# A change to a kernel

A Trainium2 kernel in Tile for eight cores. Each change is traced through the code before it is run; then its result is given, and at the end why.

## The inputs

From the reference program:

~~~python
kernel_name = 'mk_macaron_d1_jaxref_r8_d07b52'
~~~

The reference program's inputs, by name, type and shape, before any split over the cores:

~~~text
L0_attn_x: bfloat16 [4, 1024, 128]
L0_attn_w_qkv: bfloat16 [128, 384]
L0_attn_w_proj: bfloat16 [128, 128]
L0_ffn_router_w: bfloat16 [128, 14]
L0_ffn_rms_w: bfloat16 [14, 128]
L0_ffn_w1: bfloat16 [14, 128, 256]
L0_ffn_w2: bfloat16 [14, 256, 128]
L0_ffn_rms_w_s: bfloat16 [2, 128]
L0_ffn_w1_s: bfloat16 [2, 128, 256]
L0_ffn_w2_s: bfloat16 [2, 256, 128]
~~~

## The kernel

This version passes the check below.

~~~python
import math
import ml_dtypes
import numpy as np
import concourse.bass as bass
from concourse import mybir
from concourse.libnrt import PhysicalAddress, get_dma_mask_from_physical, logical_to_physical_core_id
F32 = mybir.dt.float32
BF16 = mybir.dt.bfloat16
U32 = mybir.dt.uint32
ACT = mybir.ActivationFunctionType
ALU = mybir.AluOpType
AX = mybir.AxisListType
EPS = 1e-5
RMS_EPS = 1.1920929e-07
GATE_EPS = 1e-9
NODE = 128
CHIP = 8
H, DH = 16, 8
FAR = -1024.0
EXP_RANGE = 82.0
SHIFT = -3.0
SCALE = DH ** -0.5
def input_shard_spec():
    return {"L0_attn_x": (("core_a", "core_b"), None, None)}
def _bf(a):
    return np.asarray(a, np.float32).astype(ml_dtypes.bfloat16)
def _split3(v):
    v = np.asarray(v, np.float64)
    hi = _bf(v).astype(np.float64)
    mid = _bf(v - hi).astype(np.float64)
    lo = _bf(v - hi - mid).astype(np.float64)
    return hi, mid, lo
def _tables():
    plain = np.array([2.0 ** (-0.5 * (i + 1)) for i in range(H)])
    hi, mid, lo = _split3(plain / SCALE)
    kc = np.zeros((2, 128, 8, 2, 64), np.float32)
    qc = np.zeros((2, 128, 512), np.float32)
    mk = np.zeros((2, 128, 64), np.float32)
    sc = np.zeros((128, 8), np.float32)
    tk = np.zeros((2, 1024), np.float32)
    tq = np.zeros((2, 128, 4), np.float32)
    u = np.arange(512)
    for par in range(2):
        tok_own = 2 * u + par
        tok_peer = 2 * u + 1 - par
        for r in range(4):
            for s, tok in enumerate((tok_own, tok_peer)):
                t2 = tok.reshape(8, 64)
                for j in range(3):
                    kc[par, 32 * r + 8 + j, :, s, :] = 8 * (t2 // 8)
                    kc[par, 32 * r + 11 + j, :, s, :] = t2 % 8
                for j in range(16):
                    kc[par, 32 * r + 16 + j, :, s, :] = (t2 % 128) // 8 == j
            qc[par, 32 * r + 14] = 8 * (tok_own // 8) + 4
            qc[par, 32 * r + 15] = 1
            for j in range(16):
                qc[par, 32 * r + 16 + j] = np.where(j > (tok_own % 128) // 8, FAR, 0.0)
        w = np.arange(64)
        ktok = np.concatenate([2 * w + par, 2 * w + 1 - par])
        qtok = 2 * w + par
        mk[par] = (ktok[:, None] <= qtok[None, :])
        tk[par] = np.stack([tok_own.reshape(8, 64), tok_peer.reshape(8, 64)], 1).reshape(-1)
        tq[par] = tok_own.reshape(4, 128).T
    for g in range(4):
        for r in range(4):
            h = 4 * g + r
            for j in range(2):
                sc[32 * r + 8 + 3 * j, g] = hi[h]
                sc[32 * r + 9 + 3 * j, g] = mid[h]
                sc[32 * r + 10 + 3 * j, g] = lo[h]
            sc[32 * r + 14, 4 + g] = -hi[h]
            sc[32 * r + 15, 4 + g] = SHIFT / SCALE
    kc = kc.reshape(2, 128, 1024)
    qc = qc[:, :, None, :] + sc[None, :, 0:4, None]
    lim = ((EXP_RANGE - 6.0 * plain) / (SCALE * 128 * 1.03)) ** 2
    gt = np.zeros((128, 130), np.float32)
    gt[:, 0:128] = np.kron(np.eye(16), np.ones((8, 8)))
    gt[:, 128] = np.repeat(lim ** 8, 8)
    gt[:, 129] = 1.0
    return kc, qc, mk, sc, tk, tq, gt, plain
def kernel(tc, ins, outs):
    nc = tc.nc
    x_in = ins["L0_attn_x"]
    out = outs[0]
    kc_np, qc_np, mk_np, sc_np, tk_np, tq_np, gt_np, slopes = _tables()
    kc_d = nc.inline_tensor(_bf(kc_np), name="kc_tab")
    qc_d = nc.inline_tensor(_bf(qc_np), name="qc_tab")
    mk_d = nc.inline_tensor(_bf(mk_np), name="mk_tab")
    idf_d = nc.inline_tensor(np.eye(128, dtype=np.float32), name="idf_tab")
    idb_d = nc.inline_tensor(_bf(np.eye(128)), name="idb_tab")
    sc_d = nc.inline_tensor(sc_np, name="sc_tab")
    tk_d = nc.inline_tensor(tk_np, name="tk_tab")
    tq_d = nc.inline_tensor(tq_np, name="tq_tab")
    gt_d = nc.inline_tensor(gt_np, name="gt_tab")
    misc_np = np.zeros((128, 24), np.float32)
    misc_np[:, 0:14] = np.arange(14)[None, :]
    misc_d = nc.inline_tensor(misc_np, name="misc_tab")
    parv = nc.vector.partition_id() % 2
    with (
        tc.sbuf_pool(name="const", bufs=1) as cp,
        tc.sbuf_pool(name="big", bufs=1) as bp,
        tc.sbuf_pool(name="work", bufs=2) as wp,
        tc.sbuf_pool(name="abuf", bufs=14) as ap_,
        tc.sbuf_pool(name="gbuf", bufs=4) as gp_,
        tc.sbuf_pool(name="pbuf", bufs=10) as pp_,
        tc.psum_pool(name="ps", bufs=1) as ps,
    ):
        class Bank:
            def __init__(self, tag, offset, bufs):
                self.kw = dict(tag=tag, offset=offset, bufs=bufs)
            def tile(self, shape, dtype, name):
                return ps.tile(shape, dtype, name=name, **self.kw)
        pz = Bank("z", 0, 2)
        pS = Bank("S", 0, 3)
        pSa = [Bank("S%d" % i, 4096 * i, 1) for i in range(3)]
        pye = Bank("ye", 8192, 2)
        pacc = Bank("acc", 12288, 1)
        pm = Bank("m", 14336, 1)
        xall = bp.tile([128, 4, 2, 128], BF16, name="xall")
        nc.sync.dma_start(xall[:], x_in[0].rearrange("(t p two) d -> p t two d", two=2, p=128))
        rms_b = cp.tile([16, 128], BF16, name="rms_b")
        nc.scalar.dma_start(rms_b[0:2, :], ins["L0_ffn_rms_w_s"][:])
        w1 = bp.tile([128, 16, 256], BF16, name="w1")
        w2 = bp.tile([128, 16, 2, 128], BF16, name="w2")
        nc.sync.dma_start(w1[:, 0:2], ins["L0_ffn_w1_s"][:].rearrange("e d f -> d e f"))
        nc.scalar.dma_start(rms_b[2:16, :], ins["L0_ffn_rms_w"][:])
        idb = cp.tile([128, 128], BF16, name="idb")
        nc.scalar.dma_start(idb[:], idb_d[:])
        nc.sync.dma_start(w1[:, 2:6], ins["L0_ffn_w1"][0:4].rearrange("e d f -> d e f"))
        idf = cp.tile([128, 128], F32, name="idf")
        nc.scalar.dma_start(idf[:], idf_d[:])
        rw_b = cp.tile([128, 14], BF16, name="rw_b")
        nc.scalar.dma_start(rw_b[:], ins["L0_ffn_router_w"][:])
        misc = cp.tile([128, 24], F32, name="misc")
        nc.scalar.dma_start(misc[:], misc_d[:])
        tl = cp.tile([128, 8], F32, name="tl")
        nc.vector.memset(tl[:], 0.0)
        nc.scalar.activation(tl[:], tl[:], ACT.Silu)
        warm = cp.tile([128, 512], BF16, name="warm")
        nc.vector.memset(warm[:], 0.0)
        half = cp.tile([128, 2], F32, name="half")
        nc.gpsimd.memset(half[:], -0.5)
        vaug = bp.tile([128, 8, 16, 32], BF16, name="vaug")
        nc.gpsimd.memset(vaug[:], 1.0)
        obuf = bp.tile([128, 4, 4, 2, 128], BF16, name="obuf")
        nc.vector.memset(obuf[:], 0.0)
        xt = bp.tile([128, 4, 128], BF16, name="xt")
        for a, b in ((4, 10), (10, 14)):
            nc.sync.dma_start(w1[:, 2 + a:2 + b], ins["L0_ffn_w1"][a:b].rearrange("e d f -> d e f"))
        nc.scalar.dma_start(w2[:, 0:2], ins["L0_ffn_w2_s"][:].rearrange("e (p c) d -> p e c d", c=2))
        for a, b in ((0, 4), (4, 10), (10, 14)):
            nc.sync.dma_start(w2[:, 2 + a:2 + b], ins["L0_ffn_w2"][a:b].rearrange("e (p c) d -> p e c d", c=2))
        par = nc.sync.partition_id() % 2
        wqkv = bp.tile([128, 3, 4, 4, 8], BF16, name="wqkv")
        nc.sync.dma_start(wqkv[:], ins["L0_attn_w_qkv"][:].rearrange("d (t g r k) -> d t g r k", t=3, g=4, r=4))
        qc = bp.tile([128, 4, 512], BF16, name="qc")
        nc.sync.dma_start(qc[:], qc_d[:][bass.ds(par, 1)].squeeze(0))
        kc = bp.tile([128, 2, 512], BF16, name="kc")
        nc.sync.dma_start(kc[:], kc_d[:].rearrange("two p (s n) -> two p s n", s=2)[bass.ds(par, 1)].squeeze(0))
        sc = cp.tile([128, 8], F32, name="sc")
        nc.sync.dma_start(sc[:], sc_d[:])
        gtab = cp.tile([128, 130], F32, name="gtab")
        nc.sync.dma_start(gtab[:], gt_d[:])
        mk = cp.tile([128, 64], BF16, name="mk")
        nc.sync.dma_start(mk[:], mk_d[:][bass.ds(par, 1)].squeeze(0))
        wpj = bp.tile([128, 128], BF16, name="wpj")
        nc.sync.dma_start(wpj[:], ins["L0_attn_w_proj"][:])
        def warmup(n):
            for _ in range(n):
                wz = pz.tile([128, 2, 512], F32, name="wz")
                nc.tensor.matmul(wz[:, 0], warm[:, 0:128], warm[:], start=True, stop=True)
        rmsT = cp.tile([128, 16], F32, name="rmsT")
        w1s = bp.tile([128, 16, 256], BF16, name="w1s")
        wqa = bp.tile([128, 2, 4, 4, 32], BF16, name="wqa")
        hown = bp.tile([128, 2, 256], BF16, name="hown")
        hpeer = bp.tile([128, 2, 256], BF16, name="hpeer")
        kaug = bp.tile([128, 4, 2, 512], BF16, name="kaug")
        qaug = bp.tile([128, 4, 512], BF16, name="qaug")
        x1 = bp.tile([128, 4, 128], F32, name="x1")
        x2 = bp.tile([128, 4, 128], F32, name="x2")
        def prep_w1(e, eng):
            eng.tensor_scalar(w1s[:, e], w1[:, e], rmsT[:, e:e + 1], None, ALU.mult)
        def ln_stats(src, n):
            mv = wp.tile([128, n, 2], F32, name="mv%d" % n)
            st = wp.tile([128, n, 6], F32, name="st%d" % n)
            for t in range(n):
                nc.vector.bn_stats(st[:, t], src[:, t])
            for t in range(n):
                nc.vector.bn_aggr(mv[:, t], st[:, t])
            return mv
        class Pre:
            pass
        def g_norm(p, src, n):
            mv = ln_stats(src, n)
            ab = wp.tile([128, 2, n], F32, name="ab%d" % n)
            nc.vector.tensor_scalar(ab[:, 1], mv[:, :, 1], 1.0 + RMS_EPS, RMS_EPS * EPS, ALU.mult, ALU.add)
            pw = wp.tile([128, 2, n], F32, name="pw%d" % n)
            nc.gpsimd.tensor_tensor(pw[:, 1], ab[:, 1], half[:, 0:n], ALU.pow)
            nc.vector.tensor_scalar(ab[:, 0], mv[:, :, 1], EPS, None, ALU.add)
            nc.gpsimd.tensor_tensor(pw[:, 0], ab[:, 0], half[:, 0:n], ALU.pow)
            yield
            xs = wp.tile([128, n, 128], F32, name="xs%d" % n)
            for t in range(n):
                nc.vector.tensor_scalar(xs[:, t], src[:, t], mv[:, t, 0:1], pw[:, 1, t:t + 1], ALU.subtract, ALU.mult)
            yield
            tp = pm.tile([128, n, 128], F32, name="tp%d" % n)
            for t in range(n):
                nc.tensor.transpose(tp[:, t], xs[:, t], idf[:])
            h16 = wp.tile([128, 128 * n], BF16, name="h16")
            p.h16 = h16[:]
            tpf = tp[:].rearrange("p t n -> p (t n)")
            nc.vector.tensor_copy(h16[:], tpf)
            p.lo = wp.tile([128, 128 * n], BF16, name="lo%d" % n)
            nc.vector.tensor_tensor(p.lo[:], tpf, h16[:], ALU.subtract)
            yield
            p.n = n
            p.hi = h16
            p.ir = wp.tile([128, n], F32, name="ir%d" % n)
            nc.vector.tensor_tensor(p.ir[:], pw[:, 0], ab[:, 1], ALU.mult)
            nc.vector.tensor_tensor(p.ir[:], p.ir[:], pw[:, 1], ALU.mult)
        def g_gates(p):
            n = p.n
            W = lambda shape, dt, name: wp.tile(shape, dt, name="%s_%d" % (name, n))
            lp = pm.tile([128, n, 14], F32, name="lp%d" % n)
            for t in range(n):
                nc.tensor.matmul(lp[:, t], p.hi[:, 128 * t:128 * t + 128], rw_b[:], start=True, stop=False)
                nc.tensor.matmul(lp[:, t], p.lo[:, 128 * t:128 * t + 128], rw_b[:], start=False, stop=True)
            lg = W([128, n, 14], F32, "lg")
            nc.vector.tensor_tensor(lg[:], lp[:], p.ir[:].unsqueeze(2).to_broadcast([128, n, 14]), ALU.mult)
            m8 = W([128, n, 8], F32, "m8")
            i8 = W([128, n, 8], U32, "i8")
            for t in range(n):
                nc.vector.max(m8[:, t], lg[:, t])
            ee = W([128, n, 2, 14], F32, "ee")
            d = W([128, n, 14], F32, "d")
            nc.vector.tensor_tensor(d[:], lg[:], m8[:, :, 0:1].to_broadcast([128, n, 14]), ALU.subtract)
            for t in range(n):
                nc.vector.max_index(i8[:, t], m8[:, t], lg[:, t])
            yield
            th = W([128, n, 14], F32, "th")
            nc.scalar.activation(th[:], d[:], ACT.Tanh, scale=0.5)
            idx = W([128, n, 2], F32, "idx")
            nc.vector.tensor_copy(idx[:], i8[:, :, 0:2])
            io = misc[:, 0:14].unsqueeze(1).to_broadcast([128, n, 14])
            o1 = W([128, n, 14], F32, "o1")
            o2 = W([128, n, 14], F32, "o2")
            nc.vector.tensor_tensor(o1[:], io, idx[:, :, 0:1].to_broadcast([128, n, 14]), ALU.is_equal)
            nc.vector.tensor_tensor(o2[:], io, idx[:, :, 1:2].to_broadcast([128, n, 14]), ALU.is_equal)
            yield
            nc.vector.tensor_scalar(th[:], th[:], -1.0, 1.0, ALU.mult, ALU.add)
            nc.vector.tensor_tensor(o1[:], o1[:], o2[:], ALU.add)
            rc = W([128, n, 14], F32, "rc")
            nc.vector.reciprocal(rc[:], th[:])
            nc.vector.tensor_scalar(ee[:, :, 0], rc[:], 2.0, -1.0, ALU.mult, ALU.add)
            nc.vector.tensor_tensor(ee[:, :, 1], ee[:, :, 0], o1[:], ALU.mult)
            yield
            sm = W([128, n, 2], F32, "sm")
            nc.vector.tensor_reduce(sm[:], ee[:], AX.X, ALU.add)
            dn = W([128, n], F32, "dn")
            nc.vector.scalar_tensor_tensor(dn[:], sm[:, :, 0], GATE_EPS, sm[:, :, 1], ALU.mult, ALU.add)
            nc.vector.reciprocal(dn[:], dn[:])
            p.gt = W([128, n, 16], F32, "gt")
            nc.vector.memset(p.gt[:, :, 0:2], 0.5)
            nc.vector.scalar_tensor_tensor(p.gt[:, :, 2:16], ee[:, :, 1], 0.5, dn[:].unsqueeze(2).to_broadcast([128, n, 14]), ALU.mult, ALU.mult)
        def run(*gens):
            for g in gens:
                for _ in g:
                    pass
        def u_z(k, h16):
            z = pz.tile([128, 2, 2, 256], F32, name="z")
            for e in range(2):
                for c in range(2):
                    nc.tensor.matmul(z[:, e, c], w1s[:, 2 * k + e, c::2], h16, start=True, stop=True)
            a = ap_.tile([128, 2, 2, 256], BF16, name="a")
            nc.scalar.activation(a[:], z[:], ACT.Silu)
            return a
        def u_ye(k, a):
            ye = pye.tile([128, 2, 2, 128], F32, name="ye")
            for t in range(2):
                for e in range(2):
                    for c in range(2):
                        nc.tensor.matmul(
                            ye[:, t, e], a[:, e, c, 128 * t:128 * t + 128], w2[:, 2 * k + e, c],
                            start=(t == 0 and e == 0 and c == 0), stop=(c == 1), skip_group_check=True,
                        )
            return ye
        class Ffn:
            def __init__(self, s, y, xin, dst, pooled):
                self.s, self.y, self.xin, self.dst, self.pooled = s, y, xin, dst, pooled
                self.late = []
                self.first = s == 0
                self.c = xin if not pooled else None
                self.acc = None
            def prod(self, k, ye, gt):
                gv = gt[:, :, 2 * k:2 * k + 2].unsqueeze(3).to_broadcast([128, 2, 2, 128])
                if k in self.pooled:
                    pr = gp_.tile([128, 2, 2, 128], F32, name="prf")
                    nc.vector.tensor_tensor(pr[:], ye[:], gv, ALU.mult)
                    if self.acc is None:
                        self.acc = pr
                    else:
                        nc.gpsimd.tensor_tensor(self.acc[:], self.acc[:], pr[:], ALU.add)
                    if k == self.pooled[-1]:
                        self.c = wp.tile([128, 2, 128], F32, name="cpool")
                        nc.gpsimd.tensor_tensor(self.c[:], self.acc[:, :, 0], self.xin, ALU.add)
                        nc.gpsimd.tensor_tensor(self.c[:], self.c[:], self.acc[:, :, 1], ALU.add)
                else:
                    pr = gp_.tile([128, 2, 2, 128], BF16, name="prb")
                    nc.vector.tensor_tensor(pr[:], ye[:], gv, ALU.mult)
                    self.late.append((k, pr))
            def accum(self):
                for k, pr in self.late:
                    for e in range(2):
                        nc.tensor.matmul(self.y, idb[:], pr[:, :, e], start=self.first, stop=True, skip_group_check=True)
                        self.first = False
                self.late = []
            def fold(self):
                self.accum()
                nc.vector.tensor_tensor(self.dst, self.y, self.c if not self.pooled else self.c[:], ALU.add)
        def g_attn_h(s):
            mv = ln_stats(x1[:, 2 * s:2 * s + 2], 2)
            va = wp.tile([128, 2], F32, name="va")
            nc.vector.tensor_scalar(va[:], mv[:, :, 1], EPS, None, ALU.add)
            rs = wp.tile([128, 2], F32, name="rs")
            nc.gpsimd.tensor_tensor(rs[:], va[:], half[:], ALU.pow)
            yield
            hn = wp.tile([128, 2, 128], BF16, name="hn")
            for t in range(2):
                nc.vector.tensor_scalar(hn[:, t], x1[:, 2 * s + t], mv[:, t, 0:1], rs[:, t:t + 1], ALU.subtract, ALU.mult)
            yield
            tp = pm.tile([128, 256], BF16, name="tpb")
            for t in range(2):
                nc.tensor.transpose(tp[:, 128 * t:128 * t + 128], hn[:, t], idb[:])
            nc.vector.tensor_copy(hown[:, s], tp[:])
        def phys(logical):
            return logical_to_physical_core_id(logical, 0, trn_type="TRN2")
        def engines(src, dst, n, skip=0):
            free = get_dma_mask_from_physical(src, dst)
            got = [e for e in range(16) if free >> e & 1][skip:skip + n]
            assert len(got) == n, (src, dst, free)
            return sum(1 << e for e in got)
        def send_peer(cc, s):
            for arm in tc.SwitchCoreId([mybir.EngineType.Pool], n=NODE):
                me = arm.pa.phys
                base = arm.logical - arm.logical % CHIP
                peer = phys(base + ((arm.logical % CHIP) ^ 1))
                pa = PhysicalAddress.from_phys(peer)
                cc.remote_dma(
                    hpeer[:, s], hown[:, s], remote_sem=cc.sems[s], pid=pa.pnc, routing_id=pa.rid,
                    dma_engine_mask=engines(me, peer, 8),
                )
            cc.wait_inc(cc.sems[s], 8, acquire=[hpeer[:, s]])
        def send_root(cc, sem, ts, fin):
            for arm in tc.SwitchCoreId([mybir.EngineType.Pool], n=NODE):
                me = arm.pa.phys
                rank = arm.logical % CHIP
                root = phys(arm.logical - rank)
                pa = PhysicalAddress.from_phys(root)
                ne = 8 // len(ts)
                for i, t in enumerate(ts):
                    cc.remote_dma(
                        obuf[:, t, rank // 2, rank % 2], fin[:, t % 2], remote_sem=sem, pid=pa.pnc, routing_id=pa.rid,
                        dma_engine_mask=engines(me, root, ne, ne * i),
                    )
                if rank == 0:
                    cc.wait_inc(sem, 64, acquire=[obuf[:, ts[0]:ts[-1] + 1]])
        def ho(s):
            return hown[:, s].rearrange("p (a n) -> p a n", a=4)
        def hp(s):
            return hpeer[:, s].rearrange("p (a n) -> p a n", a=4)
        def do_q(s, g):
            qp = pm.tile([128, 256], F32, name="qp")
            nc.tensor.matmul(qp[:], wqa[:, 0, g].rearrange("d r k -> d (r k)"), hown[:, s], start=True, stop=True)
            nc.vector.tensor_tensor(qaug[:, g, 256 * s:256 * s + 256], qp[:], qc[:, g, 256 * s:256 * s + 256], ALU.add)
        def put_k(kp, s, g, last):
            wk = wqa[:, 1, g].rearrange("d r k -> d (r k)")
            nc.tensor.matmul(kp[:, :, 0], wk, ho(s), start=True, stop=last, skip_group_check=True)
            nc.tensor.matmul(kp[:, :, 1], wk, hp(s), start=False, stop=last, skip_group_check=True)
        def do_k(s, g):
            kp = pm.tile([128, 4, 2, 64], F32, name="kp")
            put_k(kp[:], s, g, True)
            nc.vector.scalar_tensor_tensor(
                kaug[:, g, s], kp[:].rearrange("p a b n -> p (a b n)"), sc[:, 4 + g:5 + g], kc[:, s], ALU.add, ALU.add)
        def do_v(s):
            wv = wqkv[:, 2].rearrange("d g r k -> d (g r k)")
            vp = pm.tile([128, 4, 16, 8], F32, name="vp")
            for i, hx in enumerate((ho(s), hp(s))):
                for b in range(4):
                    nc.tensor.matmul(vp[64 * i:64 * i + 64, b].rearrange("p h k -> p (h k)"), hx[:, b], wv, start=True, stop=True, tile_position=(0, 64 * i))
            nc.vector.tensor_copy(vaug[:, 4 * s:4 * s + 4, :, 0:8].rearrange("p b h k -> p (b h) k"), vp[:].rearrange("p b h k -> p (b h) k"))
        def s_units(s, gs):
            b = 4 * s
            units = []
            for g in gs:
                if s:
                    units.append((512, [(g, 0, 0, 256, 0), (g, 1, 0, 256, 256)], False))
                    units.append((512, [(g, 2, 0, 256, 0), (g, 3, 0, 256, 256)], False))
                units.append((512, [
                    (g, b, 0, 64, 192), (g, b + 1, 64, 64, 128), (g, b + 2, 128, 64, 64), (g, b + 3, 192, 64, 0),
                    (g, b, 64, 192, 256), (g, b + 2, 192, 64, 448)], True))
            units.append((256, [(gs[0], b + 1, 128, 128, 0), (gs[1], b + 1, 128, 128, 128)], False))
            return units
        def pv_pieces(pieces, masked):
            if not masked:
                return pieces
            g, kb, q0, w, o = pieces[0]
            return [(g, kb, 0, 256, o)] + pieces[1:4] + pieces[5:]
        def attention(done):
            units = []
            for s in range(2):
                for gs in ((0, 1), (2, 3)):
                    us = s_units(s, gs)
                    for n, u in enumerate(us):
                        units.append((s, gs, n, len(us), u))
            accs = {}
            seen = set()
            pend = []
            def pv(item):
                s, gs, n, tot, (wid, pieces, masked), P = item
                if (s, gs[0]) not in accs:
                    pair = pacc.tile([128, 2, 256], F32, name="acc")
                    for n2, g in enumerate(gs):
                        accs[(s, g)] = pair[:, n2]
                for g, kb, q0, w, o in pv_pieces(pieces, masked):
                    for r in range(4):
                        nc.tensor.matmul(
                            accs[(s, g)][32 * r:32 * r + 32, q0:q0 + w], vaug[:, kb, 4 * g + r], P[r // 2][:, r % 2, o:o + w],
                            start=(s, gs, r) not in seen, stop=(n == tot - 1),
                            tile_position=(0, 32 * r), skip_group_check=True,
                        )
                        seen.add((s, gs, r))
                if n == tot - 1:
                    for g in gs:
                        ab = wp.tile([128, 256], BF16, name="accs%d" % g)
                        nc.vector.tensor_copy(ab[:], accs[(s, g)])
                        done[(s, g)] = ab
            for i, (s, gs, n, tot, u) in enumerate(units):
                wid, pieces, masked = u
                S = []
                for j in range(2):
                    S.append(pSa[j if i < 3 else (2 * i + j + 2) % 3].tile([128, 2, 512], F32, name="S"))
                for g, kb, q0, w, o in pieces:
                    for r in range(4):
                        nr = 32 if q0 + 256 * s == 64 * kb else 16
                        kr = kaug[32 * r:32 * r + nr, g, kb // 4, 128 * (kb % 4):128 * (kb % 4) + 128]
                        nc.tensor.matmul(
                            S[r // 2][:, r % 2, o:o + w], kr, qaug[32 * r:32 * r + nr, g, 256 * s + q0:256 * s + q0 + w],
                            start=True, stop=True, tile_position=(32 * r, 0),
                        )
                while len(pend) > (3 if i < 6 else 2 if i < 16 else 1):
                    pv(pend.pop(0))
                P = [pp_.tile([128, 2, 512], BF16, name="P") for _ in range(2)]
                for j in range(2):
                    nc.scalar.activation(P[j][:, :, 0:wid], S[j][:, :, 0:wid], ACT.Exp, scale=SCALE)
                    yield 2 * i + j
                    if masked:
                        v = P[j][:, :, 0:256].rearrange("p i (a n) -> p i a n", a=4)
                        eng = nc.gpsimd if j and s == 0 else nc.vector
                        eng.tensor_tensor(v, v, mk[:].unsqueeze(1).unsqueeze(1).to_broadcast([128, 2, 4, 64]), ALU.mult)
                pend.append((s, gs, n, tot, u, P))
            yield -2
            while pend:
                pv(pend.pop(0))
                yield -1
        def g_out(s, done):
            tp = pm.tile([128, 2, 16, 32], BF16, name="otp")
            for t in range(2):
                for g in range(4):
                    nc.tensor.transpose(tp[:, t, 4 * g:4 * g + 4].rearrange("p r k -> p (r k)"), done[(s, g)][:, 128 * t:128 * t + 128], idb[:])
            rec = wp.tile([128, 2, 16, 1], F32, name="rec")
            nc.vector.reciprocal(rec[:], tp[:, :, :, 8:9])
            o_ = wp.tile([128, 2, 16, 8], BF16, name="o_")
            nc.vector.tensor_tensor(o_[:], tp[:, :, :, 0:8], rec[:].to_broadcast([128, 2, 16, 8]), ALU.mult)
            os_ = [o_[:, 0], o_[:, 1]]
            yield
            tq = pm.tile([128, 2, 128], BF16, name="tq")
            for t in range(2):
                nc.tensor.transpose(tq[:, t], os_[t].rearrange("p h k -> p (h k)"), idb[:])
            oT = wp.tile([128, 2, 128], BF16, name="oT")
            nc.vector.tensor_copy(oT[:], tq[:])
            yield
            pp = pm.tile([128, 2, 128], F32, name="pp")
            for t in range(2):
                nc.tensor.matmul(pp[:, t], oT[:, t], wpj[:], start=True, stop=True)
            nc.vector.tensor_tensor(x2[:, 2 * s:2 * s + 2], pp[:], x1[:, 2 * s:2 * s + 2], ALU.add)
            yield
        flag = cp.tile([1, 1], mybir.dt.int32, name="flag")
        def g_guard():
            wq = wqkv[:, 0].rearrange("d g r k -> d (g r k)")
            wk = wqkv[:, 1].rearrange("d g r k -> d (g r k)")
            blk = gtab[:, 0:128]
            wv = wqkv[:, 2].rearrange("d g r k -> d (g r k)")
            pg = pm.tile([128, 3, 128], F32, name="pg")
            for j, w in enumerate((wq, wk, wv)):
                nc.tensor.matmul(pg[:, j], w, w, start=True, stop=True)
            gb = wp.tile([128, 3, 128], BF16, name="gb")
            nc.vector.tensor_tensor(gb[:], pg[:], blk.unsqueeze(1).to_broadcast([128, 3, 128]), ALU.mult)
            yield
            top = wp.tile([128, 1], F32, name="top")
            nc.vector.tensor_reduce(top[:], gb[:].rearrange("p a b -> p (a b)"), AX.X, ALU.max, apply_absolute_value=True)
            cur = None
            for lvl in range(3):
                pa = pm.tile([128, 2, 128], F32, name="pa")
                if lvl == 0:
                    nc.tensor.matmul(pa[:, 0], gb[:, 0], gb[:, 1], start=True, stop=True)
                    nc.tensor.matmul(pa[:, 1], gb[:, 1], gb[:, 0], start=True, stop=True)
                else:
                    nc.tensor.matmul(pa[:, 0], cur[:, 1], cur[:, 0], start=True, stop=True)
                    nc.tensor.matmul(pa[:, 1], cur[:, 0], cur[:, 1], start=True, stop=True)
                cur = wp.tile([128, 2, 128], BF16 if lvl < 2 else F32, name="gp%d" % lvl)
                nc.scalar.copy(cur[:], pa[:])
                yield
            pr = wp.tile([128, 128], F32, name="gpr")
            nc.vector.tensor_tensor(pr[:], cur[:, 0], cur[:, 1], ALU.mult)
            rs_ = wp.tile([128, 1], F32, name="grs")
            nc.vector.tensor_reduce(rs_[:], pr[:], AX.X, ALU.add)
            yield
            ph = pm.tile([128, 1], F32, name="ph")
            nc.tensor.matmul(ph[:], blk, rs_[:], start=True, stop=True)
            b1 = wp.tile([128, 1], F32, name="gb1")
            nc.vector.tensor_scalar(b1[:], ph[:], gtab[:, 128:129], None, ALU.is_gt)
            bad = wp.tile([128, 1], F32, name="gbad")
            nc.vector.scalar_tensor_tensor(bad[:], top[:], 16.0, b1[:], ALU.is_ge, ALU.add)
            yield
            pf = pm.tile([1, 1], F32, name="pf")
            nc.tensor.matmul(pf[:], bad[:], gtab[:, 129:130], start=True, stop=True)
            nc.vector.tensor_copy(flag[:], pf[:])
        def slow_attention():
            tkb = bp.tile([128, 1024], F32, name="tkb")
            nc.sync.dma_start(tkb[:], tk_d[:][bass.ds(par, 1)].squeeze(0).partition_broadcast(128))
            tqb = bp.tile([128, 4], F32, name="tqb")
            nc.sync.dma_start(tqb[:], tq_d[:][bass.ds(par, 1)].squeeze(0))
            far = bp.tile([128, 4, 1024], BF16, name="far")
            for t in range(4):
                nc.vector.tensor_scalar(far[:, t], tkb[:], tqb[:, t:t + 1], -1e30, ALU.is_gt, ALU.mult)
            for s in range(2):
                do_v(s)
            osl = bp.tile([128, 4, 16, 8], BF16, name="osl")
            for g in range(4):
                qf = bp.tile([128, 512], F32, name="qf")
                kf = bp.tile([128, 2, 512], F32, name="kf")
                for s in range(2):
                    qp = pm.tile([128, 256], F32, name="qp")
                    nc.tensor.matmul(qp[:], wqa[:, 0, g].rearrange("d r k -> d (r k)"), hown[:, s], start=True, stop=True)
                    nc.vector.tensor_copy(qf[:, 256 * s:256 * s + 256], qp[:])
                    kp = pm.tile([128, 4, 2, 64], F32, name="kp")
                    put_k(kp[:], s, g, True)
                    nc.vector.tensor_copy(kf[:, s], kp[:].rearrange("p a b n -> p (a b n)"))
                for r in range(4):
                    h = 4 * g + r
                    for t in range(4):
                        nk = 256 * (t + 1)
                        S = pS.tile([128, 2, 512], F32, name="S")
                        for c in range(0, nk, 512):
                            w = min(512, nk - c)
                            nc.tensor.matmul(
                                S[:, c // 512, 0:w], qf[32 * r:32 * r + 8, 128 * t:128 * t + 128], kf[32 * r:32 * r + 8, c // 512, 0:w],
                                start=True, stop=True, tile_position=(32 * r, 0))
                        fb = wp.tile([128, 1024], F32, name="fb")
                        nc.vector.scalar_tensor_tensor(fb[:, 0:nk], tkb[:, 0:nk], float(slopes[h]), far[:, t, 0:nk], ALU.mult, ALU.add)
                        nc.vector.scalar_tensor_tensor(
                            fb[:, 0:nk], S[:].rearrange("p a b -> p (a b)")[:, 0:nk], SCALE, fb[:, 0:nk], ALU.mult, ALU.add)
                        nm = wp.tile([128, 1], F32, name="nm")
                        nc.vector.tensor_reduce(nm[:], fb[:, 0:nk], AX.X, ALU.max, negate=True)
                        pf_ = wp.tile([128, 1024], BF16, name="pfb")
                        nc.scalar.activation(pf_[:, 0:nk], fb[:, 0:nk], ACT.Exp, bias=nm[:])
                        acc = pacc.tile([128, 32], F32, name="acc")
                        for kb in range(2 * t + 2):
                            pt = pm.tile([128, 128], BF16, name="pt")
                            nc.tensor.transpose(pt[:], pf_[:, 128 * kb:128 * kb + 128], idb[:])
                            pts = wp.tile([128, 128], BF16, name="pts")
                            nc.vector.tensor_copy(pts[:], pt[:])
                            nc.tensor.matmul(acc[:], pts[:], vaug[:, kb, h], start=(kb == 0), stop=(kb == 2 * t + 1))
                        rc_ = wp.tile([128, 1], F32, name="rcs")
                        nc.vector.reciprocal(rc_[:], acc[:, 8:9])
                        nc.vector.tensor_scalar(osl[:, t, h], acc[:, 0:8], rc_[:], None, ALU.mult)
            for t in range(4):
                tq_ = pm.tile([128, 128], BF16, name="tq")
                nc.tensor.transpose(tq_[:], osl[:, t].rearrange("p h k -> p (h k)"), idb[:])
                oT = wp.tile([128, 128], BF16, name="oTs")
                nc.vector.tensor_copy(oT[:], tq_[:])
                pp = pm.tile([128, 128], F32, name="pp")
                nc.tensor.matmul(pp[:], oT[:], wpj[:], start=True, stop=True)
                nc.vector.tensor_tensor(x2[:, t], pp[:], x1[:, t], ALU.add)
        def chain(*gens):
            for g in gens:
                yield from g
        ov = out[:].rearrange("b (t p q) d -> p t b (q d)", t=4, q=2)
        ENG = {mybir.EngineType.Activation, mybir.EngineType.PE, mybir.EngineType.DVE, mybir.EngineType.Pool}
        with tc.collective(
            replica_groups=[list(range(8))], shared_outs=[hpeer[:], obuf[:]], sems=5,
        ) as cc:
            P1 = Pre(), Pre()
            seq = [(s, k) for s in range(2) for k in range(8)]
            with tc.manual_schedule(engines=ENG):
                nc.vector.tensor_copy(xt[:], xall[:, :, bass.ds(parv, 1)].squeeze(2))
                warmup(8)
                rmp = pm.tile([128, 16], BF16, name="rmp")
                nc.tensor.transpose(rmp[:], rms_b[:], idb[0:16, 0:16])
                warmup(5)
                nc.scalar.copy(rmsT[:], rmp[:])
                for e in range(4):
                    nc.scalar.activation(w1s[:, e], w1[:, e], ACT.Copy, scale=rmsT[:, e:e + 1])
                a = []
                def z_next():
                    s, k = seq[len(a)]
                    a.append(u_z(k, P1[s].h16))
                nA, nB = (g_norm(P1[s], xt[:, 2 * s:2 * s + 2], 2) for s in range(2))
                gA, gB = (g_gates(P1[s]) for s in range(2))
                next(nA)
                warmup(2)
                next(nA)
                prep_w1(4, nc.vector)
                prep_w1(5, nc.vector)
                for e in range(10, 13):
                    prep_w1(e, nc.gpsimd)
                next(nA)
                z_next()
                run(nA)
                next(gA)
                z_next()
                prep_w1(6, nc.vector)
                prep_w1(7, nc.vector)
                next(gA)
                next(nB)
                for e in range(13, 16):
                    prep_w1(e, nc.gpsimd)
                nc.gpsimd.memset(wqa[:], 0.0)
                for t in range(2):
                    nc.gpsimd.tensor_copy(wqa[:, t, :, :, 0:8], wqkv[:, t])
                z_next()
                z_next()
                next(gA)
                prep_w1(8, nc.vector)
                prep_w1(9, nc.vector)
                run(gA)
                late_pre = chain(nB, gB)
                ye = {}
                yt = pacc.tile([128, 2, 2, 128], F32, name="y")
                F = [Ffn(s, yt[:, s], xt[:, 2 * s:2 * s + 2], x1[:, 2 * s:2 * s + 2], (1, 2, 3)) for s in range(2)]
                def do_ye(n):
                    ye[n] = u_ye(seq[n][1], a[n])
                LATE = (6, 7)
                upto = (6, 7, 8, 9, 10, 11, 11, 12, 13, 14, 15, 16)
                def step(n):
                    if n + 1 < 8 + LATE[0] and n + 1 not in ye:
                        do_ye(n + 1)
                    s, k = seq[n]
                    F[s].accum()
                    F[s].prod(k, ye[n], P1[s].gt)
                    while len(a) < (upto[n] if n < 12 else 16):
                        z_next()
                        if len(a) == 16:
                            nc.scalar.activation(tl[:], a[15][:, 0, 0, 0:8], ACT.Exp)
                    next(late_pre, None)
                    if 3 <= n <= 8 or n in (11, 12):
                        next(guard, None)
                do_ye(0)
                z_next()
                guard = g_guard()
                for n in range(9):
                    step(n)
                F[0].fold()
                hA = g_attn_h(0)
                next(hA)
                step(9)
                next(hA)
                run(hA)
                step(10)
            send_peer(cc, 0)
            with tc.manual_schedule(engines=ENG):
                step(11)
                do_q(0, 0)
                step(12)
                run(guard)
                do_q(0, 1)
                step(13)
                do_k(0, 0)
                F[1].fold()
            fin = [wp.tile([128, 2, 128], BF16, name="fin") for _ in range(2)]
            def ffn2(P2, a2, f):
                ys = []
                def f_z():
                    s, k = seq[len(a2)]
                    a2.append(u_z(k, P2[s].h16))
                yt2 = pacc.tile([128, 2, 2, 128], F32, name="y")
                F2 = [Ffn(s, yt2[:, s], x2[:, 2 * s:2 * s + 2], fin[s][:], ((1, 2, 3), (1, 2))[s]) for s in range(2)]
                def f_ye(n):
                    ys.append((n, u_ye(seq[n][1], a2[n])))
                def f_prod():
                    n, ye_ = ys.pop(0)
                    s, k = seq[n]
                    F2[s].accum()
                    F2[s].prod(k, ye_, P2[s].gt)
                    if k == 7:
                        F2[s].fold()
                for n in range(15):
                    next(f, None)
                    while len(a2) < min(16, n + 3):
                        f_z()
                    f_ye(n)
                    if len(ys) > 1:
                        f_prod()
                f_prod()
                yl = []
                for i in range(2):
                    y = pye.tile([128, 2, 128], F32, name="yel")
                    for e in range(2):
                        for c in range(2):
                            nc.tensor.matmul(
                                y[:, e], a2[15][:, e, c, 128 * i:128 * i + 128], w2[:, 14 + e, c],
                                start=(e == 0 and c == 0), stop=(c == 1), skip_group_check=True)
                    yl.append(y)
                F2[1].accum()
                cf = wp.tile([128, 2, 128], F32, name="cf")
                nc.vector.tensor_tensor(cf[:], yt2[:, 1], F2[1].c[:], ALU.add)
                for i in range(2):
                    for e in range(2):
                        nc.vector.scalar_tensor_tensor(
                            fin[1][:, i] if e else cf[:, i], yl[i][:, e], P2[1].gt[:, i, 14 + e:15 + e], cf[:, i], ALU.mult, ALU.add)
            def late_ffn():
                y = pacc.tile([128, 2, 128], F32, name="yl")
                G = Ffn(0, y[:], x1[:, 2:4], x1[:, 2:4], ())
                for k in LATE:
                    ye_ = u_ye(k, a[8 + k])
                    G.accum()
                    G.prod(k, ye_, P1[1].gt)
                    yield
                G.fold()
            def fast():
                p0, p1 = Pre(), Pre()
                done = {}
                a2 = []
                att = attention(done)
                with tc.manual_schedule(engines=ENG):
                    L = late_ffn()
                    for i in att:
                        if i == 0:
                            do_k(0, 1)
                            next(L)
                        elif i == 2:
                            do_q(0, 2)
                            next(L)
                        elif i == 3:
                            do_k(0, 2)
                        elif i == 5:
                            do_v(0)
                        elif i == 6:
                            do_q(0, 3)
                            run(L)
                        elif i == 7:
                            do_k(0, 3)
                            hB = g_attn_h(1)
                            next(hB)
                        elif i == 8:
                            next(hB)
                        elif i == 9:
                            run(hB)
                            break
                send_peer(cc, 1)
                with tc.manual_schedule(engines=ENG):
                    f = None
                    def z2():
                        s, k = seq[len(a2)]
                        a2.append(u_z(k, p0.h16))
                    for i in att:
                        if i in QH:
                            do_q(1, QH.index(i))
                        elif i == VH:
                            do_v(1)
                        elif i in KH:
                            do_k(1, KH.index(i))
                        if i == 18:
                            f = chain(g_out(0, done), g_norm(p0, x2[:, 0:2], 2), g_gates(p0))
                        elif i == -2:
                            nc.scalar.activation(tl[:], tl[:], ACT.Silu)
                            run(f)
                            z2()
                        elif i == -1:
                            z2()
                        if f and i >= 0 and i % 2 == 0:
                            next(f, None)
                    while len(a2) < 3:
                        z2()
                    f = chain(g_out(1, done), g_norm(p1, x2[:, 2:4], 2), g_gates(p1))
                    ffn2((p0, p1), a2, f)
            def slow():
                L = late_ffn()
                run(L)
                run(g_attn_h(1))
                send_peer(cc, 1)
                slow_attention()
                p0, p1 = Pre(), Pre()
                run(g_norm(p0, x2[:, 0:2], 2), g_gates(p0))
                run(g_norm(p1, x2[:, 2:4], 2), g_gates(p1))
                ffn2((p0, p1), [], iter(()))
            QH = (10, 12, 21, 27)
            VH = 16
            KH = (14, 17, 25, 31)
            unsafe = nc.values_load(flag[0:1, 0:1], min_val=0, max_val=256)
            with tc.If(unsafe == 0, preferred_fallthrough_block=True) as arms:
                fast()
            with arms.Else():
                slow()
            for i, ts in enumerate(((0, 1), (2,), (3,))):
                send_root(cc, cc.sems[2 + i], ts, fin[ts[0] // 2])
                for t in ts:
                    (nc.scalar if t == 3 else nc.sync).dma_start(ov[:, t], obuf[:, t].rearrange("p b q d -> p b (q d)"))
~~~

## The check

Each version is built for the chip and then run in the instruction-level simulator with its race detector on. The run must end, and the outputs must be finite and agree with the reference within bounds. A version can fail by a data race, a semaphore race, a deadlock, NaN or inf, wrong values, a read of memory that it has not written, or a refusal by the build. The simulator fills memory that was never written with NaN and refuses most reads of bytes that still belong to an earlier tile. Tile gives a tile its slot at its first write; tiles of one tag take their slots in the order in which the code first writes them, while other ready work may be reordered; a deadlock over slots is found when the kernel is built.

## Change 1, to the kernel above

~~~diff
--- before.py
+++ after.py
@@ -259,7 +259,7 @@
             dn = W([128, n], F32, "dn")
             nc.vector.scalar_tensor_tensor(dn[:], sm[:, :, 0], GATE_EPS, sm[:, :, 1], ALU.mult, ALU.add)
             nc.vector.reciprocal(dn[:], dn[:])
-            p.gt = W([128, n, 16], F32, "gt")
+            p.gt = gp_.tile([128, n, 16], F32, name="gt")
             nc.vector.memset(p.gt[:, :, 0:2], 0.5)
             nc.vector.scalar_tensor_tensor(p.gt[:, :, 2:16], ee[:, :, 1], 0.5, dn[:].unsqueeze(2).to_broadcast([128, n, 14]), ALU.mult, ALU.mult)
         def run(*gens):
@@ -684,7 +684,7 @@
                     s, k = seq[len(a2)]
                     a2.append(u_z(k, P2[s].h16))
                 yt2 = pacc.tile([128, 2, 2, 128], F32, name="y")
-                F2 = [Ffn(s, yt2[:, s], x2[:, 2 * s:2 * s + 2], fin[s][:], ((1, 2, 3), (1, 2))[s]) for s in range(2)]
+                F2 = [Ffn(s, yt2[:, s], x2[:, 2 * s:2 * s + 2], fin[s][:], ((1, 2, 3, 4, 5), (1, 2))[s]) for s in range(2)]
                 def f_ye(n):
                     ys.append((n, u_ye(seq[n][1], a2[n])))
                 def f_prod():
@@ -695,7 +695,8 @@
                     if k == 7:
                         F2[s].fold()
                 for n in range(15):
-                    next(f, None)
+                    for _ in range(2 if n in (1, 5) else 1):
+                        next(f, None)
                     while len(a2) < min(16, n + 3):
                         f_z()
                     f_ye(n)
@@ -775,14 +776,12 @@
                         elif i == -2:
                             nc.scalar.activation(tl[:], tl[:], ACT.Silu)
                             run(f)
-                            z2()
-                        elif i == -1:
-                            z2()
                         if f and i >= 0 and i % 2 == 0:
                             next(f, None)
-                    while len(a2) < 3:
-                        z2()
                     f = chain(g_out(1, done), g_norm(p1, x2[:, 2:4], 2), g_gates(p1))
+                    z2()
+                    next(f)
+                    z2()
                     ffn2((p0, p1), a2, f)
             def slow():
                 L = late_ffn()
~~~

### Trace

1. Hunks in order.
 - Hunk 1: `p.gt` moves from `wp` (2 slots, tag `gt_2`) to `gp_` (4 slots, tag `gt`), 2·16·4 = 128 B per slot.
 - Hunk 2: in the second FFN, half 0 pools k = 1..5 instead of 1..3. This touches tags `prf`, `prb` and `cpool`, the Pool queue, and the `acc` bank through `accum`.
 - Hunk 3: `next(f, None)` runs twice at n = 1 and n = 5.
 - Hunk 4: the `z2()` calls at i = -2 and -1 and the fill to 3 go. After the attention loop come `f = chain(...)`, `z2()`, `next(f)`, `z2()`. This touches `z` slots, bank `m`, `a` slots and the index of `a2`.

2. Hunk 1: who writes `gt`, and are there enough slots? The writers are unchanged: `memset(p.gt[:, :, 0:2])` fills columns 0..1 and the `scalar_tensor_tensor` fills 2..15, so all 16 columns are covered before `prod` reads them. The fast path makes four such tiles: P1[0], P1[1], p0, p1. Four slots hold all four with no wait. The slow path also adds two to the P1 pair. Space grows by 4·128 − 2·128 = 256 B per partition, which is small. All users are VectorE in SBUF, so the operands stay legal.

3. Hunk 2, slots of `prf`. Half 0 now creates five `prf` tiles, while `gp_` has four slots. Does k = 5 starve?
 - k = 1: `self.acc = pr`, held until the two `cpool` adds after k = 5.
 - k = 2: `pr` is read by the GpSimd `tensor_tensor(self.acc, self.acc, pr)`, its last reader.
 - k = 3 and k = 4 are alike.
 - k = 5 needs a slot. The accumulator holds one; the other three carry k = 2, 3, 4, each ending at its own add, issued before k = 5.

 A tile takes its slot at its first write, from the free pool, so k = 5 takes the slot that k = 2 freed. A strict rotation of four would instead hand k = 5 the accumulator's slot and lock up; the allocation is from free slots, so that reading does not hold.

4. Can the Pool add for k = 2 stand behind something that waits for VectorE's k = 5 product? In order, Pool has: the two `pow` operations of `g_norm(p1)` (segment 4, at n = 1), then the adds for k = 2, 3, 4, 5, then the two `cpool` adds. The `pow` inputs `ab` come from VectorE before `prod(0)`. No Pool entry ahead of the k = 2 add needs a later product. The wait runs forward only.

5. Hunk 2, the PSUM accumulation. Half 0's `late` list is now k = 0, 6, 7. At loop n = 2, `f_prod` handles k = 1 and `accum` issues k = 0 with `start=self.first` True, then False. Afterwards `accum` is empty until the `f_prod` for k = 7, which issues k = 6, and `fold` issues k = 7. All later matmuls have `start=False`. `yt2` is 2·2·128·4 = 2048 B, one bank, and its only `start=True` is that first one. By the Trainium skill's page on PSUM, this flag clears the whole bank's bits and later unflagged matmuls overwrite where the bit is clear. Half 1 (`first = s == 0` False) starts at the product for n = 9 on columns not yet written since, so it overwrites. Half 0's bits stay set from k = 0, so 6 and 7 add.

6. Is `self.c` ready, and complete? It is made when `k == self.pooled[-1]`, now 5, as acc[e=0] + `xin` + acc[e=1]; k = 1..5 are in `acc` and 0, 6, 7 in `y`: all eight pairs once each. `fold` reads it at k = 7, a tracked dependency. Pooling in float32 loses no precision against bf16 `prb`. The two halves make two `cpool` tiles of two slots; the stage-one ones were consumed by `F[s].fold()`.

7. Hunk 3, generator positions. `chain` has segments: 1–3 `g_out`, 4 stats, 5 `xs`, 6 `tp`/`h16`/`lo`, 7 `ir` plus router logits and maxima, 8 tanh and one-hots, 9 weights, 10 `gt`. Segment 1 runs before `ffn2`. Then n = 0: 2; n = 1: 3 and 4; n = 2: 5; n = 3: 6; n = 4: 7; n = 5: 8 and 9; n = 6: 10. The default in `next(f, None)` covers later trips.

8. Who needs these? `f_z` reaches `seq[8] = (1, 0)` when n + 3 = 9, so n = 6; `p1.h16` was set at n = 3. `P2[1].gt` is first read by the product for n = 8, at loop n = 9; it was set at n = 6. `F2[1].xin`, `x2[:, 2:4]`, is written in segment 3. All precede their reads. The `h16` tag has two slots: p1 takes P1[1]'s, whose last z matmul is stage one.

9. Doubled segments and bank `m` (one slot): segment 3 writes `pp`, segment 4 has no PSUM tile; 8 and 9 have none. So no second `m` tile is demanded before the first is drained. Segment 4's `bn_stats` reads what segment 3's VectorE add wrote; Tile orders that.

10. Hunk 4. By i = -2 p0's gates have ended, so `p0.h16` and `p0.gt` exist. The loop then drains `pend`, and `done[(1, g)]` is filled for all four groups before `next(f)` calls `g_out(1, done)`. `a2` holds 2 on entry. At n = 0, `while len(a2) < min(16, 3)` makes the third before `u_ye(0)`; the last reaches 16 at n = 13. `u_ye(0, a2[0])` finds its tile.

11. Does the new order on TensorE lock? z(0) goes to `z`, over `S0` or `S1`; their Exps were issued before -2. The `otp` transposes wait for VectorE's `accs` copies, which depend on earlier `pv` matmuls, and on `m`, freed by VectorE's read of `kp`. z(1) takes the other slot. z(2) needs the Silu of a2[0], already queued on ScalarE. The `tq` transposes at n = 0 wait for `o_`, whose inputs precede them. `ye` at 8192 lies over `S2`, long read. `a` has 14 slots; a2[14] is made at n = 12 after `u_ye(0)`. No cycle appears.

12. Slow path: `ffn2(..., [], iter(()))` gives `next(f, None)` None twice, with both `Pre` complete; `f_z` fills three at n = 0. The five-`prf` order of step 3 applies.

13. Weighing: the riskiest new access is the fifth `prf` write against the long-held accumulator. It is closed by `nc.gpsimd.tensor_tensor(self.acc[:], self.acc[:], pr[:], ALU.add)`, which ends k = 2's tile before k = 5. Generator order, banks and accumulation close with margin. The forecast is a pass, the remaining doubt being slot choice in the build.

Verdict before the run: it passes the check (chance of passing: 85 in 100).

### Result

The version passed the check.

## Why change 1 passed

A near version deadlocked:

~~~text
concourse.bass_interp.DeadlockException: Deadlock detected!
Tile gt_2_2112 (needed by I-2113, InstMemset from kernel.py::263) is waiting for a slot of tag 'gt_2' (without tag= or offset=, a tile's tag is its name) of pool 'work' (bufs=2); all of that tag's slots are held by gt_2_1843, gt_2_534.
Tile ye_2144 (needed by I-2145, InstMatmult from kernel.py::282) is waiting for a slot of tag 'ye' (without tag= or offset=, a tile's tag is its name) of pool 'ps' (bufs=2); all of that tag's slots are held by ye_2095, ye_2122.
If the tiles on a line above must be live at the same time, raise bufs= for their tag or give some of them another tag.
[cut]
~~~

From that version to this one:

~~~diff
--- before.py
+++ after.py
@@ -260,5 +260,5 @@
             nc.vector.scalar_tensor_tensor(dn[:], sm[:, :, 0], GATE_EPS, sm[:, :, 1], ALU.mult, ALU.add)
             nc.vector.reciprocal(dn[:], dn[:])
-            p.gt = W([128, n, 16], F32, "gt")
+            p.gt = gp_.tile([128, n, 16], F32, name="gt")
             nc.vector.memset(p.gt[:, :, 0:2], 0.5)
             nc.vector.scalar_tensor_tensor(p.gt[:, :, 2:16], ee[:, :, 1], 0.5, dn[:].unsqueeze(2).to_broadcast([128, n, 14]), ALU.mult, ALU.mult)
~~~

The place most likely to break was `p.gt`. One `next(f)` runs before `ffn2`, and `for _ in range(2 if n in (1, 5) else 1):` advances the generator twice on two trips, so p1's `gt` is written at n = 6. At that trip `f_prod` has yet to handle n = 5, 6 and 7, which all read p0's `gt`. Three gate tiles are then live: p0's, p1's and, likely, P1[1]'s, because `late_ffn` reads it in both arms of the `If` and its slot is likely not free inside an arm.

The near version had two slots. Its message shows them held by gt_2_534 (likely P1[1]'s) and gt_2_1843 (likely p0's), with the memset of gt_2_2112 waiting. Under `manual_schedule` VectorE keeps code order, so the products for n = 5 to 7 stand behind that memset, and p0's slot cannot come free. The `ye` line follows: ye_2144 waits on ye_2095 and ye_2122, which those products drain.

`p.gt = gp_.tile([128, n, 16], F32, name="gt")` gives four slots for the four gate tiles on a path. In the original kernel the same write came at n = 9, after p0's last product at n = 8. The rule comes from the message and the code.

On a chip. No chip run of this version is shown, and a pass in the simulator leaves that open.

The trace in hindsight. The forecast was right. Step 2 decided it: "Four slots hold all four with no wait" closes the danger that the near run shows, though the trace never asked why two slots would fail.

Step 7's count is right (segment 10 at n = 6), but it was not set against p0's products, which run until n = 8.

Step 13 misranks: "the riskiest new access is the fifth `prf` write". The near run stopped at `gt`, three tiles live against two slots.

Step 11's "`a` has 14 slots" overlooks a[14] and a[15], which both arms read. Likely 12 are free, so a2[12] at n = 10 is the first to wait, still after `u_ye(0)`.

The pass settles the free-slot assumption of step 3 as far as the build goes.

To carry over. When a generator that creates tiles is advanced earlier under a manual schedule, count the tiles of each of its tags live at the new write, including any tile that both arms of an `If` read, and check that no engine's queue puts that write ahead of the last reader of the slot it needs.
